# A change to a kernel

A Trainium2 kernel in raw Bass. Each change is traced through the code before it is run; then its result is given, and at the end why.

## The inputs

From the reference program:

~~~python
kernel_name = 'mk_decoder_postln_d1_seqx_r8_08af9e'
~~~

The reference program's inputs, by name, type and shape:

~~~text
x: float32 [2, 256, 512]
ctx_4096: float32 [2, 512, 512]
L0_attn_A_log: float32 [512, 16]
L0_attn_D: float32 [512]
L0_attn_x_proj_w: float32 [48, 512]
L0_attn_dt_proj_w: float32 [512, 16]
L0_attn_dt_proj_b: float32 [512]
L0_xattn_Wq: float32 [512, 4096]
L0_xattn_Wk: float32 [512, 1024]
L0_xattn_Wv: float32 [512, 1024]
L0_xattn_Wo: float32 [4096, 512]
L0_xattn_q_norm_w: float32 [128]
L0_xattn_k_norm_w: float32 [128]
L0_ffn_W_gate: float32 [512, 8]
L0_ffn_b_gate: float32 [8]
L0_ffn_W_e: float32 [8, 512, 512]
L0_ffn_b_e: float32 [8, 512]
~~~

## The kernel

This version passes the check below. Parts that the changes do not touch are left out, as marked.

~~~python
import concourse.bass as bass
from concourse import mybir
from contextlib import ExitStack
fp32 = mybir.dt.float32
fp16 = mybir.dt.float16
u32 = mybir.dt.uint32
ALU = mybir.AluOpType
ACT = mybir.ActivationFunctionType
AX = mybir.AxisListType
P = 128
NB, SX, SC, DM = 2, 256, 512, 512
NT = NB * SX
TT = NT // P
CT = NB * SC // P
HC = DM // P
NS, DTR = 16, 16
NCH = 4
NPC = NS // NCH
KVH, HD, GRP = 8, 128, 4
KX = SX
KL = SC + SX
KT = KL // P
SLOTS = GRP * TT
# ... lines 24 to 30 stand in the diff
    ctx = ExitStack()
    with ctx:
        def sb(name, shape, dt=fp32):
            return ctx.enter_context(nc.sbuf_tensor(name, shape, dt))
        def sem(name):
            return ctx.enter_context(nc.semaphore(name))
        class Arena:
            def __init__(self, name, kbytes):
                self.t, self.at, self.size = sb(name, [P, kbytes * 256]), 0, kbytes * 256
            def view(self, words, dt=fp32):
                v = self.t[:, self.at:self.at + words]
                self.at += words
                assert self.at <= self.size, (self.at, self.size)
                return v if dt == fp32 else v.bitcast(dt)
            def again(self):
                self.at = 0
        kTc = [sb(f"kTc_{s}", [P, KVH, NB * SC], fp16) for s in ("hi", "lo")]
        Vc = [sb(f"Vc_{s}", [P, CT, KVH * HD], fp16) for s in ("hi", "lo")]
        x1 = sb("x1", [P, TT, DM])
        ident = sb("ident", [P, P])
        ones = sb("ones", [P, 1])
        half = sb("half", [P, 8])
        dtb_s = sb("dtb_s", [P, HC])
        dsk_s = sb("dsk_s", [P, HC])
# ... lines 55 to 62 stand in the diff
        mx = sb("mx", [P, SLOTS])
        negb = sb("negb", [P, SLOTS])
        lsum = sb("lsum", [P, SLOTS])
# ... lines 66 to 68 left out
        wg_s = sb("wg_s", [P, HC, NE])
        bg_s = sb("bg_s", [P, NE])
        iot = sb("iot", [P, NE])
        RA = Arena("RA", 48)
        pc = [RA.view(PIECES * 256, fp16).rearrange("p (k n) -> p k n", k=PIECES) for _ in range(2)]
        RA.again()
        q = [RA.view(GRP * NT // 2, fp16).rearrange("p (h n) -> p h n", h=GRP) for _ in range(2)]
        sqq = RA.view(NT)
        pt = [[RA.view(KL // 2, fp16).rearrange("p (k n) -> p k n", k=KT) for _ in range(2)] for _ in range(2)]
        oT = [RA.view(GRP * NT // 2, fp16).rearrange("p (h n) -> p h n", h=GRP) for _ in range(2)]
# ... lines 79 to 102 stand in the diff
        xh = [RB.view(HC * NT // 2, fp16).rearrange("p (c t) -> p c t", c=HC) for _ in range(2)]
        wA = [RB.view(HC * DM // 2, fp16).rearrange("p (c n) -> p c n", c=HC) for _ in range(2)]
        wA_f = RB.view(HC * DM).rearrange("p (c n) -> p c n", c=HC)
        wB = [RB.view(HC * DM // 2, fp16).rearrange("p (c n) -> p c n", c=HC) for _ in range(2)]
# ... lines 107 to 130 stand in the diff
            "o_hi", "o_lo", "wo_mm", "wo_add", "q_mm", "q_hi", "q_sq", "q_lo", "ss_mm", "ss_read", "cq_done",
            "lg_mm", "lg_b", "lg_top", "lg_ix", "lg_f", "lg_eq", "lg_w", "f_mm", "z_done", "relu_done", "acc_done",
# ... lines 133 to 171 stand in the diff
            sp.dma_start(be_s, be.partition_broadcast(P)).then_inc(S["ld_be"], 16)
            with sp.Fori(1, KVH + NE // 2) as i:
                sp.wait_ge(S["a_split"], i)
                sp.dma_start(wA_f, wa[i]).then_inc(S["a_ld"], 16)
                sp.wait_ge(S["b_split"], i)
                sp.dma_start(wB_f, wb[i]).then_inc(S["b_ld"], 16)
            for t in range(TT):
                sp.wait_ge(S["ln_x"], 2 * TT + t + 1)
                sp.dma_start(out[t], x1[:, t, :]).then_inc(S["o_dma"], 16)
            sp.wait_ge(S["o_dma"], 16 * TT)
        @block.gpsimd
        def _(pool):
            pool.memset(ident[:, :], 0.0).then_inc(S["const_ready"], 1)
# ... lines 185 to 188 left out
            pool.memset(half[:, :], -0.5).then_inc(S["const_ready"], 1)
            for e in range(NE):
                pool.memset(iot[:, e:e + 1], float(e)).then_inc(S["const_ready"], 1)
            def waited():
                pool.sem_inc(S["pool_waited"], 1)
            def hi_lo(src, hi, lo, s_hi, n, s_lo):
# ... lines 195 to 225 stand in the diff
                f, w, ld, h, sp_ = ((wA_f, wA, "a_ld", "a_hi", "a_split"), (wB_f, wB, "b_ld", "b_hi", "b_split"))[s]
                if c == 0:
                    pool.wait_ge(S[ld], 16 * i + 16)
                    waited()
                pool.tensor_scalar(w[0][:, c, :], f[:, c, :], 1.0, 1.0, ALU.mult, ALU.mult).then_inc(S[h], 1)
                pool.wait_ge(S[h], 4 * i + c + 1)
                last = pool.tensor_tensor(w[1][:, c, :], f[:, c, :], w[0][:, c, :], ALU.subtract)
                if c == HC - 1:
                    last.then_inc(S[sp_], 1)
            def ln_rstd(k):
                pool.wait_ge(S["ln_mv"], TT * (k + 1))
                pool.tensor_scalar(rstd[:, :], mv[:, :, 1], LN_EPS, 1.0, ALU.add, ALU.mult).then_inc(S["ln_eps"], 1)
# ... lines 238 to 250 stand in the diff
                pool.tensor_tensor(cq[:, h, :], ssq[:, h, :], half[:, 0:TT], ALU.pow).then_inc(S["cq_done"], 1)
            for h in range(GRP - 1):
# ... lines 253 to 282 left out
            pool.wait_ge(S["wo_mm"], 4 * KVH)
            for c in range(HC):
                w_piece(1, KVH, c)
            with pool.Fori(1, NE // 2) as k:
                for c in range(HC):
                    w_piece(0, KVH + k, c, (S["f_mm"], 8 * k - 4) if c == 0 else None)
                for c in range(HC):
                    w_piece(1, KVH + k, c, (S["f_mm"], 8 * k) if c == 0 else None)
# ... lines 291 to 356 stand in the diff
                for blk in range(2):
                    k_square(j, blk)
# ... lines 359 to 361 left out
            def q_evac(g, h, first=False):
                n = 4 * g + h
                act.wait_ge(S["q_mm"], n + 1)
                act.activation(q[0][:, h, :], PG[:, :], ACT.Copy).then_inc(S["q_hi"], 1)
                if not (first and h == 0):
                    act.wait_ge(S["ss_mm"], n)
                act.activation(sqq, PG[:, :], ACT.Square).then_inc(S["q_sq"], 1)
            def slot(g, s, first=False, final=False):
# ... lines 370 to 380 left out
                act.activation(Pb[s % 4], PS[s % 2][:, 0:KL], ACT.Exp, scale=cq[:, h, t:t + 1],
                               bias=negb[:, s:s + 1], accum_out=lsum[:, s:s + 1]).then_inc(S["exp_done"], 1)
# ... lines 383 to 400 left out
            for s in range(3):
# ... lines 402 to 407 left out
                else:
                    act.wait_ge(S["pv_done"], n - 2)
                    act.activation(oT[0][:, 3, :], PO[:, :], ACT.Copy).then_inc(S["o_hi"], 1)
# ... lines 411 to 422 left out
            with act.Fori(1, NE // 2) as ep:
                for u in range(2):
                    for t in range(TT):
# ... lines 426 to 433 stand in the diff
            def step(ins):
# ... lines 435 to 514 stand in the diff
                for t in range(TT):
                    dve.wait_ge(S["ln_st"], TT * k + t + 1)
# ... lines 517 to 519 left out
                for t in range(TT):
                    dve.tensor_scalar(x1[:, t, :], x1[:, t, :], mv[:, t, 0:1], rstd[:, t:t + 1],
                                      ALU.subtract, ALU.mult).then_inc(S["ln_x"], 1)
            def xT_low(k):
# ... lines 524 to 538 stand in the diff
                    v_low(j, blk, *[Vx[w][:, t, 512 * blk:512 * blk + 512] for w in range(2)])
                    k_low(j, blk, *kd[blk])
            def q_low(g, h):
                dve.wait_ge(S["q_hi"], 4 * g + h + 1)
                dve.wait_ge(S["q_sq"], 4 * g + h + 1)
                dve.tensor_tensor(q[1][:, h, :], PG[:, :], q[0][:, h, :], ALU.subtract).then_inc(S["q_lo"], 1)
            def ss_evac(g, h):
                dve.wait_ge(S["ss_mm"], 4 * g + h + 1)
                dve.tensor_scalar(ssq[:, h, :], PG[:, 0:TT], HD * RMS_EPS, None, ALU.add).then_inc(S["ss_read"], 1)
            def pt_low(n, s):
                dve.wait_ge(S["pt_hi"], n - 1)
                dve.tensor_tensor(pt[s % 2][1], PTT[:, 0:KL].rearrange("p (k n) -> p k n", k=KT), pt[s % 2][0],
                                  ALU.subtract).then_inc(S["pt_lo"], 1)
            def o_low(n, h):
                dve.wait_ge(S["o_hi"], n)
                dve.tensor_tensor(oT[1][:, h, :], PO[:, :], oT[0][:, h, :], ALU.subtract).then_inc(S["o_lo"], 1)
# ... lines 555 to 601 left out
            for t in range(TT):
                wo_add(KVH - 1, t)
            dve.wait_ge(S["wo_add"], 4 * KVH)
# ... lines 605 to 611 stand in the diff
                    .then_inc(S["lg_b"], 1)
            for t in range(TT):
# ... lines 614 to 629 left out
            def bias(ep, u, t, first=False):
# ... lines 631 to 654 left out
            norm(2)
# ... lines 656 to 720 stand in the diff
                        if c == 0:
# ... lines 722 to 728 stand in the diff
                j = t + CT
                def srcx(a, c):
                    return xh[a][:, c, bass.ts(t, P)]
# ... lines 732 to 737 left out
            def q_job(g, h):
# ... lines 739 to 741 left out
                for w, a in PASS:
                    for c in range(HC):
                        last = pe.matmul(PG[:, :], wA[w][:, c, h * HD:(h + 1) * HD], xh[a][:, c, :],
# ... lines 745 to 747 left out
            def ss_job(g, h):
                pe.wait_ge(S["q_sq"], 4 * g + h + 1)
                pe.wait_ge(S["q_lo"], 4 * g + h + 1)
                for t in range(TT):
                    last = pe.matmul(PG[:, t:t + 1], sqq[:, t * P:(t + 1) * P], ones[:, :], start=True, stop=True)
                last.then_inc(S["ss_mm"], 1)
            def wo_job(g, t):
# ... lines 755 to 758 left out
                for a, w in PASS:
                    for h in range(GRP):
                        last = pe.matmul(PG[:, :], oT[a][:, h, t * P:(t + 1) * P], wB[w][:, h, :],
# ... lines 762 to 785 left out
            def values(g, s, n, first):
# ... lines 787 to 793 left out
                for w, a in PASS:
                    for k in range(KT):
                        v = Vc[w][:, b * 4 + k, bass.ts(g, HD)] if k < 4 else Vx[w][:, b * 2 + k - 4, bass.ts(g, HD)]
                        last = pe.matmul(PO[:, t * P:(t + 1) * P], v, pt[(s - 3) % 2][a][:, k, :],
# ... lines 798 to 800 left out
            def slot(g, s, first=False, final=False):
# ... lines 802 to 815 left out
                if not final:
                    if s in (9, 11, 13, 15):
# ... lines 818 to 824 left out
                            pe.wait_ge(S["ss_read"], 4 * g + 4 + h)
# ... lines 826 to 832 stand in the diff
                    pe.wait_ge(S["ss_read"], h)
# ... lines 834 to 848 left out
            for t in range(TT):
                pe.wait_ge(S["wo_add"], 4 * (KVH - 1) + t)
# ... lines 851 to 857 stand in the diff
                                     start=(c == 0), stop=(c == HC - 1))
                last.then_inc(S["lg_mm"], 1)
            pe.wait_ge(S["lg_b"], TT)
            pe.wait_ge(S["xT_lo"], 2 * HC)
            def expert(ep, u, first=False):
                pe.wait_ge(S[("a_split", "b_split")[u]], KVH + 1 + ep)
                w = (wA, wB)[u]
                for t in range(TT):
# ... lines 866 to 868 left out
                    for a, l in PASS:
                        for c in range(HC):
                            last = pe.matmul(fbank[t], xh[a][:, c, t * P:(t + 1) * P], w[l][:, c, :],
# ... lines 872 to 879 left out
def flat(a):
    return a.rearrange("p c t -> p (c t)")
def kernel(x, ctx_4096, L0_attn_A_log, L0_attn_D, L0_attn_x_proj_w, L0_attn_dt_proj_w, L0_attn_dt_proj_b,
# ... lines 883 to 889 left out
    def chunked(w, cols):
        w = a(w)
# ... lines 892 to 899 stand in the diff
    arrays = {
        "xT": a(x).reshape(NT, DM).T,
# ... lines 902 to 917 left out
    args = {k: nc.dram_tensor(k, v.shape, mybir.dt.from_np(v.dtype), kind="ExternalInput").ap() for k, v in arrays.items()}
    args["scratch"] = nc.dram_tensor("scratch", (2 * NS, NT), fp32).ap()
    args["out"] = nc.dram_tensor("out", (TT, P, DM), fp32, kind="ExternalOutput").ap()
# ... lines 921 to 923 left out
~~~

## The check

Each version is built for the chip and then run in the instruction-level simulator with its race detector on. The run must end, and the outputs must be finite and agree with the reference within bounds. A version can fail by a data race, a semaphore race, a deadlock, NaN or inf, wrong values, a read of memory that it has not written, or a refusal by the build. The simulator fills memory that was never written with NaN and refuses most reads of bytes that still belong to an earlier tile.

## Change 1, to the kernel above

~~~diff
--- before.py
+++ after.py
@@ -24,7 +24,8 @@
 NE = 8
 RMS_EPS, LN_EPS = 1e-6, 1e-5
 PIECES = 8 + CT + 8
-PC_K, PC_C, PC_V = 0, 8, 16
+PC_K, PC_V = 0, 12
+PC_C = (8, 16)
 SLOT_LD = 4
 def decoder_layer(nc, xT, pieces, wx, wdt, dtb, alog, dskip, qnw, knw, wa, wb,
                   wg, bg, be, scratch, out):
@@ -55,8 +56,9 @@
         A_s = sb("A_s", [P, HC * NS])
         qkw = sb("qkw", [P, 1])
         knw_s = sb("knw_s", [P, 1])
-        ssk = sb("ssk", [P, 2, 4])
-        rk = sb("rk", [P, 2, 4])
+        xd = sb("xd", [P, SX])
+        ssk = sb("ssk", [P, KVH])
+        rk = sb("rk", [P, KVH])
         lnst = sb("lnst", [P, TT, 6])
         mv = sb("mv", [P, TT, 2])
         rstd = sb("rstd", [P, TT])
@@ -79,24 +81,23 @@
         be_s = RA.view(NE * DM).rearrange("p (e n) -> p e n", e=NE)
         zb = [RA.view(DM) for _ in range(2)]
         rb = [RA.view(DM) for _ in range(2)]
-        RB = Arena("RB", 86)
+        RB = Arena("RB", 84)
         Bb = RB.view(NS * SX).rearrange("p (n t) -> p n t", n=NS)
         Cb = RB.view(NS * SX).rearrange("p (n t) -> p n t", n=NS)
         xT_s = RB.view(HC * NT).rearrange("p (c t) -> p c t", c=HC)
         dA = [RB.view(NPC * SX) for _ in range(2)]
         W = [RB.view(NPC * SX) for _ in range(NCH)]
         stg = [RB.view(DM) for _ in range(SLOT_LD)]
-        dt_s = RB.view(HC * NT).rearrange("p (c t) -> p c t", c=HC)
-        kn = RB.view(DM)
-        ksq = RB.view(DM)
-        u_s = RB.view(SX)
-        yt = RB.view(SX)
-        wdt_s, xp_s, wx_s = kn, ksq, yt[:, 0:HC * 48].rearrange("p (c r) -> p c r", c=HC)
+        dt_s = RB.view(NB * HC * SX).rearrange("p (j t) -> p j t", j=NB * HC)
+        kn = [RB.view(DM) for _ in range(2)]
+        u_s = Vc[1][:, CT - 1, 0:512].bitcast(fp32)
+        wdt_s, xp_s, wx_s = kn[0], kn[1], u_s[:, 0:HC * 48].rearrange("p (c r) -> p c r", c=HC)
         dA_all = RB.t[:, 2 * NS * SX + HC * NT:2 * NS * SX + HC * NT + 2 * NPC * SX]
-        W_all = RB.t[:, 2 * NS * SX + HC * NT + 2 * NPC * SX:2 * NS * SX + HC * NT + 2 * NPC * SX + NCH * NPC * SX]
-        sp_e = dA_all[:, 0:HC * NT].rearrange("p (c t) -> p c t", c=HC)
-        sp_l = W_all[:, 0:HC * NT].rearrange("p (c t) -> p c t", c=HC)
-        sp_u = W_all[:, HC * NT:2 * HC * NT].rearrange("p (c t) -> p c t", c=HC)
+        x1_all = x1[:, :, :].rearrange("p t n -> p (t n)")
+        HW = HC * SX
+        sp_e = [dA_all[:, 0:HW], x1_all[:, 0:HW]]
+        sp_l = [dA_all[:, HW:2 * HW], x1_all[:, HW:2 * HW]]
+        sp_u = [Vc[0][:, 4 + 2 * b:6 + 2 * b, :].rearrange("p k n -> p (k n)").bitcast(fp32) for b in range(NB)]
         RB.again()
         kTx = [RB.view(KVH * NT // 2, fp16).rearrange("p (h n) -> p h n", h=KVH) for _ in range(2)]
         Vx = [RB.view(TT * 512, fp16).rearrange("p (k n) -> p k n", k=TT) for _ in range(2)]
@@ -107,24 +108,28 @@
         wB_f = RB.view(HC * DM).rearrange("p (c n) -> p c n", c=HC)
         Pb_at = RB.at
         Pb = [RB.view(KL) for _ in range(4)]
+        RB.at = Pb_at
+        x2T = RB.view(HC * NT).rearrange("p (c t) -> p c t", c=HC)
         lgt, top, wsel, wtmp = (RB.view(TT * NE).rearrange("p (t e) -> p t e", t=TT) for _ in range(4))
         tix = RB.view(TT * NE, u32).rearrange("p (t e) -> p t e", t=TT)
         tixf = RB.view(TT * 2).rearrange("p (t e) -> p t e", t=TT)
-        x2T = RB.t[:, Pb_at:Pb_at + HC * NT].rearrange("p (c t) -> p c t", c=HC)
         def pb(name, banks):
             return ctx.enter_context(nc.psum_tensor(name, [P, banks * 512], fp32))
         PS = [pb("PS0", 2), pb("PS1", 2)]
         PTT, PO, PG = pb("PTT", 2), pb("PO", 1), pb("PG", 1)
-        kvp = [PS[0][:, 0:512], PS[0][:, 512:1024]]
-        ktp, yp, rp = PS[1][:, 0:512], PS[1][:, 512:768], PTT[:, 0:256]
+        kvp = [PS[0][:, 0:512], PS[0][:, 512:1024], PO[:, :], PG[:, :]]
+        ktp = [PS[1][:, 0:512], PS[1][:, 512:1024]]
+        yp = PTT[:, :].rearrange("p (t n) -> p t n", t=2)[:, :, 0:P]
+        dtp = [[PTT[:, c * SX:(c + 1) * SX] for c in range(HC)],
+               [PS[1][:, 512:768], PS[1][:, 768:1024], PG[:, 0:SX], PG[:, SX:2 * SX]]]
         four = [PO[:, :], PG[:, :], PTT[:, 0:512], PTT[:, 512:1024]]
         fbank = [PS[0][:, 0:512], PS[0][:, 512:1024], PS[1][:, 0:512], PS[1][:, 512:1024]]
         S = {n: sem(n) for n in (
             "ld_x", "ld_small", "ld_be", "const_ready", "xp_mm", "xp_sb", "bc_out", "dtl_mm", "sp_abs",
             "sp_exp", "sp_ln", "sp_v", "A_exp", "A_ready", "qkw_ready", "split_v", "split_p", "dt_ready",
             "split_hi_v", "split_hi_p",
-            "zero_ready", "u_ready", "dA_ready", "dBx_ready", "h_ready", "g_ready", "y_mm", "y_add", "y_ready",
-            "r_tr", "r_ev", "kv_mm", "k_sq", "k_ss", "rk_tmp", "k_r", "k_n", "k_tr", "k_hi", "k_lo", "v_hi", "v_lo",
+            "zero_ready", "xd_ready", "u_ready", "dA_ready", "dBx_ready", "h_ready", "g_ready", "pair_added", "y_mm",
+            "r_ev", "kv_mm", "k_sq", "rk_tmp", "k_r", "k_n", "k_tr", "k_hi", "k_lo", "v_hi", "v_lo",
             "ln_st", "ln_mv", "ln_eps", "ln_rstd", "ln_x", "xT_tr", "xT_hi", "xT_lo", "xT_f",
             "a_ld", "a_hi", "a_split", "b_ld", "b_hi", "b_split",
             "s_mm", "mx_done", "negb_done", "exp_done", "rl_done", "norm_done", "t_done", "pt_hi", "pt_lo", "pv_done",
@@ -133,39 +138,27 @@
             "o_dma", "pool_waited")}
         pc_ld = [sem(f"pc_ld{k}") for k in range(SLOT_LD)]
         bc_ld = [sem(f"bc_ld{c}") for c in range(NCH)]
-        N_SMALL = 10
+        N_SMALL = 9
         block = ctx.enter_context(nc.Block())
+        def bc_chunk(eng, b, c):
+            for dst, row in ((Bb, 0), (Cb, NS)):
+                src = scratch[row + c * NPC:row + (c + 1) * NPC, b * SX:(b + 1) * SX]
+                eng.dma_start(dst[:, c * NPC:(c + 1) * NPC, :], src.partition_broadcast(P)).then_inc(bc_ld[c], 16)
         @block.sync
         def _(sp):
             sp.dma_start(xT_s, xT.rearrange("(c p) t -> p c t", p=P)).then_inc(S["ld_x"], 16)
-            small = [(wx_s, wx.rearrange("(c p) r -> p c r", p=P)), (wdt_s[0:DTR, :], wdt), (dtb_s[:, :], dtb),
-                     (A_s[:, :], alog), (dsk_s[:, :], dskip), (qkw[:, :], qnw), (knw_s[:, :], knw)]
-            for dst, src in small:
-                sp.dma_start(dst, src).then_inc(S["ld_small"], 16)
             def piece(i, k):
                 sp.dma_start(stg[k], pieces[i * SLOT_LD + k, :, :]).then_inc(pc_ld[k], 16)
-            def bc(b):
-                for c in range(NCH):
-                    if b:
-                        sp.wait_ge(S["g_ready"], HC * NCH * b - NCH + c + 1)
-                    for dst, row in ((Bb, 0), (Cb, NS)):
-                        src = scratch[row + c * NPC:row + (c + 1) * NPC, b * SX:(b + 1) * SX]
-                        sp.dma_start(dst[:, c * NPC:(c + 1) * NPC, :], src.partition_broadcast(P)).then_inc(bc_ld[c], 16)
             for k in range(SLOT_LD):
                 piece(0, k)
-            sp.wait_ge(S["xp_sb"], 1)
-            sp.dma_start(scratch, xp_s[DTR:DTR + 2 * NS, :]).then_inc(S["bc_out"], 16)
-            sp.wait_ge(S["bc_out"], 16)
-            bc(0)
             with sp.Fori(1, PIECES // SLOT_LD) as i:
                 for k in range(SLOT_LD):
                     sp.wait_ge(S["split_v"] if k < 2 else S["split_p"], 2 * i - 1 + k % 2)
                     piece(i, k)
-            sp.dma_start(wg_s[:, :, :], wg.rearrange("(c p) e -> p c e", p=P)).then_inc(S["ld_small"], 16)
-            sp.dma_start(bg_s[:, :], bg.partition_broadcast(P)).then_inc(S["ld_small"], 16)
-            bc(1)
-            sp.wait_ge(S["r_ev"], NB * HC)
-            sp.wait_ge(S["y_ready"], NB * HC)
+            for c in range(NCH):
+                sp.wait_ge(S["g_ready"], HC * NCH - NCH + c + 1)
+                bc_chunk(sp, 1, c)
+            sp.wait_ge(S["r_ev"], NB * HC + 1)
             sp.dma_start(wA_f, wa[0]).then_inc(S["a_ld"], 16)
             sp.dma_start(wB_f, wb[0]).then_inc(S["b_ld"], 16)
             sp.wait_ge(S["kv_mm"], 4 * (CT + TT))
@@ -195,31 +188,49 @@
                 pool.tensor_scalar(hi, src, 1.0, 1.0, ALU.mult, ALU.mult).then_inc(s_hi, 1)
                 pool.wait_ge(s_hi, n + 1)
                 pool.tensor_tensor(lo, src, hi, ALU.subtract).then_inc(s_lo, 1)
-            for i in range(PIECES // SLOT_LD):
+            def split(i):
                 for k in (2, 3):
                     pool.wait_ge(pc_ld[k], 16 * i + 16)
                     hi_lo(stg[k], pc[0][:, i * SLOT_LD + k, :], pc[1][:, i * SLOT_LD + k, :],
                           S["split_hi_p"], 2 * i + k - 2, S["split_p"])
-            def rk_of(j, blk):
-                pool.wait_ge(S["k_ss"], 2 * j + blk + 2)
+            def rk_of(j):
+                pool.wait_ge(S["k_sq"], 2 * j + 2)
                 waited()
-                pool.tensor_scalar(rk[:, blk, :], ssk[:, blk, :], 1.0 / HD, RMS_EPS, ALU.mult, ALU.add)\
-                    .then_inc(S["rk_tmp"], 1)
-                pool.wait_ge(S["rk_tmp"], 2 * j + blk + 1)
-                pool.tensor_tensor(rk[:, blk, :], rk[:, blk, :], half[:, 0:4], ALU.pow).then_inc(S["k_r"], 1)
-            for b in range(NB):
-                with pool.Fori(0, HC) as i:
-                    j = i + HC * b
-                    for c in range(NCH):
-                        pool.wait_ge(bc_ld[c], 32 * (b + 1))
-                        if c == 0:
-                            pool.wait_ge(S["u_ready"], j + 1)
-                        pool.wait_ge(S["y_mm"], NCH * j + c + 1)
-                        ub = u_s.unsqueeze(1).broadcast_to([P, NPC, SX])
-                        pool.tensor_tensor(W[c].rearrange("p (n t) -> p n t", n=NPC), Bb[:, c * NPC:(c + 1) * NPC, :],
-                                           ub, ALU.mult).then_inc(S["dBx_ready"], 1)
-                        if c >= 1 and c < 3:
-                            rk_of(j, c - 1)
+                pool.tensor_scalar(rk[:, :], ssk[:, :], 1.0 / HD, RMS_EPS, ALU.mult, ALU.add).then_inc(S["rk_tmp"], 1)
+                pool.wait_ge(S["rk_tmp"], j + 1)
+                pool.tensor_tensor(rk[:, :], rk[:, :], half[:, :], ALU.pow).then_inc(S["k_r"], 1)
+            def scan_step(b, i, first=False):
+                j = i + HC * b
+                pool.tensor_tensor(u_s, dt_s[:, j, :], xT_s[:, i, b * SX:(b + 1) * SX], ALU.mult)\
+                    .then_inc(S["u_ready"], 1)
+                for c in range(NCH):
+                    pool.wait_ge(bc_ld[c], 32 * (b + 1))
+                    if c == 0:
+                        pool.wait_ge(S["u_ready"], j + 1)
+                    pool.wait_ge(S["pair_added"] if c % 2 == 0 else S["y_mm"], 2 * j + c // 2 + 1)
+                    ub = u_s.unsqueeze(1).broadcast_to([P, NPC, SX])
+                    pool.tensor_tensor(W[c].rearrange("p (n t) -> p n t", n=NPC), Bb[:, c * NPC:(c + 1) * NPC, :],
+                                       ub, ALU.mult).then_inc(S["dBx_ready"], 1)
+                    if c == 2:
+                        rk_of(j)
+                if first:
+                    split(3)
+                    split(4)
+                for c in (0, 2):
+                    pool.wait_ge(S["g_ready"], NCH * j + c + 2)
+                    pool.tensor_tensor(W[c + 1], W[c + 1], W[c], ALU.add).then_inc(S["pair_added"], 1)
+                    if first and c == 0:
+                        split(5)
+            for i in range(3):
+                split(i)
+            pool.sem_inc(S["pair_added"], 2)
+            pool.wait_ge(S["dt_ready"], 1)
+            scan_step(0, 0, first=True)
+            with pool.Fori(1, HC) as i:
+                scan_step(0, i)
+            pool.wait_ge(S["dt_ready"], 2)
+            with pool.Fori(0, HC) as i:
+                scan_step(1, i)
             def w_piece(s, i, c, free=None):
                 if free:
                     pool.wait_ge(*free)
@@ -238,13 +249,11 @@
                 pool.wait_ge(S["ln_eps"], k + 1)
                 pool.tensor_tensor(rstd[:, :], rstd[:, :], half[:, 0:TT], ALU.pow).then_inc(S["ln_rstd"], 1)
             ln_rstd(0)
-            pool.wait_ge(S["y_ready"], NB * HC)
-            pool.wait_ge(S["r_tr"], NB * HC)
+            pool.wait_ge(S["y_mm"], 2 * NB * HC + 2)
             for c in range(HC):
                 w_piece(0, 0, c)
             with pool.Fori(CT, CT + TT) as j:
-                for blk in range(2):
-                    rk_of(j, blk)
+                rk_of(j)
             def cq_of(n):
                 h = n[1]
                 pool.wait_ge(S["ss_read"], 4 * n[0] + h + 1)
@@ -291,66 +300,86 @@
             ln_rstd(2)
         @block.scalar
         def _(act):
+            small = [(wx_s, wx.rearrange("(c p) r -> p c r", p=P)), (wdt_s[0:DTR, :], wdt), (dtb_s[:, :], dtb),
+                     (A_s[:, :], alog), (dsk_s[:, :], dskip), (qkw[:, :], qnw), (knw_s[:, :], knw),
+                     (wg_s[:, :, :], wg.rearrange("(c p) e -> p c e", p=P)), (bg_s[:, :], bg.partition_broadcast(P))]
+            assert len(small) == N_SMALL
+            for dst, src in small:
+                act.dma_start(dst, src).then_inc(S["ld_small"], 16)
             act.wait_ge(S["xp_mm"], 1)
             act.activation(xp_s[0:48, :], PS[1][0:48, 512:1024], ACT.Copy).then_inc(S["xp_sb"], 1)
-            act.wait_ge(S["ld_small"], 16 * 7)
+            act.wait_ge(S["xp_sb"], 1)
+            act.dma_start(scratch, xp_s[DTR:DTR + 2 * NS, :]).then_inc(S["bc_out"], 16)
+            act.wait_ge(S["ld_small"], 16 * N_SMALL)
             act.activation(A_s[:, :], A_s[:, :], ACT.Exp).then_inc(S["A_exp"], 1)
-            for c in range(HC):
-                act.wait_ge(S["dtl_mm"], c + 1)
-                act.activation(dt_s[:, c, :], four[c], ACT.Abs, bias=dtb_s[:, c:c + 1]).then_inc(S["sp_abs"], 1)
-            act.wait_ge(S["sp_abs"], HC)
-            act.activation(sp_e, dt_s, ACT.Exp, scale=-1.0).then_inc(S["sp_exp"], 1)
-            act.wait_ge(S["sp_exp"], 1)
-            act.activation(sp_l, sp_e, ACT.Ln, bias=1.0).then_inc(S["sp_ln"], 1)
-            act.wait_ge(S["dt_ready"], 1)
+            for b in range(NB):
+                act.wait_ge(S["dtl_mm"], HC * (b + 1))
+                for c in range(HC):
+                    act.activation(dt_s[:, HC * b + c, :], dtp[b][c], ACT.Abs, bias=dtb_s[:, c:c + 1])\
+                        .then_inc(S["sp_abs"], 1)
+                if b == 0:
+                    act.wait_ge(S["bc_out"], 16)
+                    for c in range(NCH):
+                        bc_chunk(act, 0, c)
+                act.wait_ge(S["sp_abs"], HC * (b + 1))
+                act.activation(sp_e[b], flat(dt_s[:, HC * b:HC * b + HC, :]), ACT.Exp, scale=-1.0)\
+                    .then_inc(S["sp_exp"], 1)
+            for b in range(NB):
+                act.wait_ge(S["sp_exp"], b + 1)
+                act.activation(sp_l[b], sp_e[b], ACT.Ln, bias=1.0).then_inc(S["sp_ln"], 1)
             act.wait_ge(S["A_ready"], 1)
             act.wait_ge(S["zero_ready"], 2)
-            def exps(i, b, c):
-                j = i + HC * b
+            def exps(j, c):
+                i = j[1]
+                j = j[0]
                 act.wait_ge(S["h_ready"], NCH * j + c + 1)
                 for n in range(NPC):
-                    last = act.activation(dA[c % 2][:, n * SX + 1:(n + 1) * SX], dt_s[:, i, b * SX + 1:(b + 1) * SX],
+                    last = act.activation(dA[c % 2][:, n * SX + 1:(n + 1) * SX], dt_s[:, j, 1:SX],
                                           ACT.Exp, scale=A_s[:, bass.ds(i * NS + c * NPC + n, 1)])
                 last.then_inc(S["dA_ready"], 1)
             def k_square(j, blk):
                 act.wait_ge(S["kv_mm"], 4 * j + blk + 1)
-                act.wait_ge(S["k_ss"], 2 * j + blk + 1)
-                act.activation(ksq, kvp[blk], ACT.Square).then_inc(S["k_sq"], 1)
+                act.wait_ge(S["k_tr"], 2 * j + blk + 1)
+                for h in range(4):
+                    last = act.activation(kn[blk][:, h * HD:(h + 1) * HD], kvp[blk][:, h * HD:(h + 1) * HD], ACT.Square,
+                                          accum_out=ssk[:, 4 * blk + h:4 * blk + h + 1])
+                last.then_inc(S["k_sq"], 1)
             def k_high(j, blk, dst):
-                act.wait_ge(S["k_tr"], 2 * j + blk + 2)
-                act.activation(dst, ktp.rearrange("p (h t) -> p h t", h=4), ACT.Copy, scale=qkw[:, 0:1])\
+                act.wait_ge(S["k_tr"], 2 * j + blk + 3)
+                act.activation(dst, ktp[blk].rearrange("p (h t) -> p h t", h=4), ACT.Copy, scale=qkw[:, 0:1])\
                     .then_inc(S["k_hi"], 1)
             def v_high(j, blk, dst):
                 act.wait_ge(S["kv_mm"], 4 * j + 2 + blk + 1)
-                act.activation(dst, kvp[blk], ACT.Copy).then_inc(S["v_hi"], 1)
-            act.wait_ge(S["bc_out"], 16)
-            act.wait_ge(S["qkw_ready"], 1)
+                act.activation(dst, kvp[2 + blk], ACT.Copy).then_inc(S["v_hi"], 1)
+            act.wait_ge(S["qkw_ready"], 2)
+            act.wait_ge(S["dt_ready"], 1)
             for b in range(NB):
+                if b:
+                    act.wait_ge(S["dt_ready"], 2)
                 with act.Fori(0, HC) as i:
                     j = i + HC * b
                     kd = [kTc[0][:, 4 * k:4 * k + 4, bass.ts(j, P)] for k in range(2)]
                     vd = [Vc[0][:, j, 512 * k:512 * k + 512] for k in range(2)]
-                    exps(i, b, 0)
-                    exps(i, b, 1)
+                    act.activation(xd[:, :], xT_s[:, i, b * SX:(b + 1) * SX], ACT.Copy, scale=dsk_s[:, bass.ds(i, 1)])\
+                        .then_inc(S["xd_ready"], 1)
+                    exps((j, i), 0)
+                    exps((j, i), 1)
                     k_square(j, 0)
-                    exps(i, b, 2)
+                    exps((j, i), 2)
                     k_square(j, 1)
-                    exps(i, b, 3)
+                    exps((j, i), 3)
                     v_high(j, 0, vd[0])
+                    v_high(j, 1, vd[1])
                     k_high(j, 0, kd[0])
                     k_high(j, 1, kd[1])
-                    v_high(j, 1, vd[1])
-                    act.wait_ge(S["r_tr"], j + 1)
-                    act.activation(x1[:, 2 * b:2 * b + 2, bass.ts(i, P)], rp.rearrange("p (t c) -> p t c", t=2),
-                                   ACT.Copy).then_inc(S["r_ev"], 1)
+                    act.wait_ge(S["y_mm"], 2 * j + 4)
+                    act.activation(x1[:, 2 * b:2 * b + 2, bass.ts(i, P)], yp, ACT.Copy).then_inc(S["r_ev"], 1)
             def xT_high(k, wide):
                 for c in range(HC):
                     act.wait_ge(S["xT_tr"], HC * k + c + 1)
                     if wide:
                         act.activation(x2T[:, c, :], four[c], ACT.Copy).then_inc(S["xT_f"], 1)
                     act.activation(xh[0][:, c, :], four[c], ACT.Copy).then_inc(S["xT_hi"], 1)
-            act.wait_ge(S["y_ready"], NB * HC)
-            act.wait_ge(S["dBx_ready"], NB * HC * NCH)
             xT_high(0, False)
             with act.Fori(0, TT) as t:
                 j = t + CT
@@ -426,8 +455,18 @@
                         relu(ep, u, t)
         @block.vector
         def _(dve):
-            dve.wait_ge(S["ld_small"], 16 * 7)
+            def split(i, k):
+                dve.wait_ge(pc_ld[k], 16 * i + 16)
+                dve.tensor_copy(pc[0][:, i * SLOT_LD + k, :], stg[k]).then_inc(S["split_hi_v"], 1)
+                dve.wait_ge(S["split_hi_v"], 2 * i + k + 1)
+                dve.tensor_tensor(pc[1][:, i * SLOT_LD + k, :], stg[k], pc[0][:, i * SLOT_LD + k, :], ALU.subtract)\
+                    .then_inc(S["split_v"], 1)
+            dve.wait_ge(S["ld_small"], 16 * N_SMALL)
             dve.tensor_tensor(qkw[:, :], qkw[:, :], knw_s[:, :], ALU.mult).then_inc(S["qkw_ready"], 1)
+            dve.tensor_scalar(dsk_s[:, :], dsk_s[:, :], 1.0, None, ALU.add).then_inc(S["qkw_ready"], 1)
+            for i in range(2):
+                split(i, 0)
+                split(i, 1)
             dve.wait_ge(S["A_exp"], 1)
             dve.tensor_scalar(A_s[:, :], A_s[:, :], -1.0, None, ALU.mult).then_inc(S["A_ready"], 1)
             v = [0]
@@ -435,80 +474,73 @@
                 v[0] += 1
                 ins.then_inc(S["sp_v"], 1)
                 dve.wait_ge(S["sp_v"], v[0])
-            dve.wait_ge(S["sp_exp"], 1)
-            step(dve.tensor_scalar(sp_u, sp_e, 1.0, None, ALU.add))
-            step(dve.scalar_tensor_tensor(flat(dt_s), flat(sp_u), -1.0, flat(sp_e), ALU.add, ALU.subtract))
-            step(dve.reciprocal(sp_u, sp_u))
-            step(dve.tensor_tensor(dt_s, dt_s, sp_u, ALU.mult))
-            dve.wait_ge(S["sp_ln"], 1)
-            step(dve.tensor_tensor(sp_l, sp_l, dt_s, ALU.subtract))
-            for c in range(HC):
-                last = dve.tensor_scalar(dt_s[:, c, :], four[c], dtb_s[:, c:c + 1], 0.0, ALU.add, ALU.max)
-            step(last)
-            dve.tensor_tensor(dt_s, dt_s, sp_l, ALU.add).then_inc(S["dt_ready"], 1)
-            dve.wait_ge(S["sp_ln"], 1)
-            dve.wait_ge(S["dt_ready"], 1)
-            for k in range(2):
-                z = dA[k].rearrange("p (n t) -> p n t", n=NPC)[:, :, 0:1]
-                dve.memset(z, 0.0).then_inc(S["zero_ready"], 1)
-            dve.sem_inc(S["y_mm"], NCH)
-            dve.sem_inc(S["h_ready"], 2)
-            def split(i, k):
-                dve.wait_ge(pc_ld[k], 16 * i + 16)
-                dve.tensor_copy(pc[0][:, i * SLOT_LD + k, :], stg[k]).then_inc(S["split_hi_v"], 1)
-                dve.wait_ge(S["split_hi_v"], 2 * i + k + 1)
-                dve.tensor_tensor(pc[1][:, i * SLOT_LD + k, :], stg[k], pc[0][:, i * SLOT_LD + k, :], ALU.subtract)\
-                    .then_inc(S["split_v"], 1)
-            with dve.Fori(0, PIECES // SLOT_LD) as i:
-                split(i, 0)
-                split(i, 1)
-            def k_sums(j, blk):
-                dve.wait_ge(S["k_sq"], 2 * j + blk + 1)
-                dve.tensor_reduce(ssk[:, blk, :], ksq.rearrange("p (h d) -> p h d", h=4), AX.X, ALU.add)\
-                    .then_inc(S["k_ss"], 1)
-            def k_norm(j, blk, first=False):
-                dve.wait_ge(S["k_r"], 2 * j + blk + 1)
-                dve.wait_ge(S["k_tr"], 2 * j + blk + 1)
-                dve.tensor_tensor(kn.rearrange("p (h d) -> p h d", h=4), kvp[blk].rearrange("p (h d) -> p h d", h=4),
-                                  rk[:, blk, :].unsqueeze(2).broadcast_to([P, 4, HD]), ALU.mult).then_inc(S["k_n"], 1)
+            for b in range(NB):
+                e, l, u = sp_e[b], sp_l[b], sp_u[b]
+                d = flat(dt_s[:, HC * b:HC * b + HC, :])
+                dve.wait_ge(S["sp_exp"], b + 1)
+                step(dve.tensor_scalar(u, e, 1.0, None, ALU.add))
+                step(dve.scalar_tensor_tensor(d, u, -1.0, e, ALU.add, ALU.subtract))
+                step(dve.reciprocal(u, u))
+                step(dve.tensor_tensor(d, d, u, ALU.mult))
+                if b == 0:
+                    split(2, 0)
+                    split(2, 1)
+                dve.wait_ge(S["sp_ln"], b + 1)
+                step(dve.tensor_tensor(l, l, d, ALU.subtract))
+                for c in range(HC):
+                    last = dve.tensor_scalar(dt_s[:, HC * b + c, :], dtp[b][c], dtb_s[:, c:c + 1], 0.0, ALU.add, ALU.max)
+                step(last)
+                dve.tensor_tensor(d, d, l, ALU.add).then_inc(S["dt_ready"], 1)
+                if b == 0:
+                    dve.wait_ge(S["dt_ready"], 1)
+                    for k in range(2):
+                        z = dA[k].rearrange("p (n t) -> p n t", n=NPC)[:, :, 0:1]
+                        dve.memset(z, 0.0).then_inc(S["zero_ready"], 1)
+                    dve.sem_inc(S["h_ready"], 2)
+            def k_norm(j, blk):
+                dve.wait_ge(S["k_r"], j + 1)
+                dve.tensor_tensor(kn[blk].rearrange("p (h d) -> p h d", h=4), kvp[blk].rearrange("p (h d) -> p h d", h=4),
+                                  rk[:, 4 * blk:4 * blk + 4].unsqueeze(2).broadcast_to([P, 4, HD]), ALU.mult).then_inc(S["k_n"], 1)
             def k_low(j, blk, hi, lo):
                 dve.wait_ge(S["k_hi"], 2 * j + blk + 1)
-                dve.scalar_tensor_tensor(lo, ktp.rearrange("p (h t) -> p h t", h=4), qkw[:, 0:1], hi,
+                dve.scalar_tensor_tensor(lo, ktp[blk].rearrange("p (h t) -> p h t", h=4), qkw[:, 0:1], hi,
                                          ALU.mult, ALU.subtract).then_inc(S["k_lo"], 1)
             def v_low(j, blk, hi, lo):
                 dve.wait_ge(S["v_hi"], 2 * j + blk + 1)
-                dve.tensor_tensor(lo, kvp[blk], hi, ALU.subtract).then_inc(S["v_lo"], 1)
-            for b in range(NB):
-                with dve.Fori(0, HC) as i:
-                    j = i + HC * b
-                    kd = [[kTc[w][:, 4 * k:4 * k + 4, bass.ts(j, P)] for w in range(2)] for k in range(2)]
-                    vd = [[Vc[w][:, j, 512 * k:512 * k + 512] for w in range(2)] for k in range(2)]
-                    def scan(c):
-                        dve.wait_ge(S["dA_ready"], NCH * j + c + 1)
-                        dve.wait_ge(S["dBx_ready"], NCH * j + c + 1)
-                        dve.tensor_tensor_scan(W[c], dA[c % 2], W[c], 0.0, ALU.mult, ALU.add).then_inc(S["h_ready"], 1)
-                        dve.wait_ge(S["h_ready"], NCH * j + c + 3)
-                        dve.tensor_tensor(W[c], W[c], Cb[:, c * NPC:(c + 1) * NPC, :].rearrange("p n t -> p (n t)"),
-                                          ALU.mult).then_inc(S["g_ready"], 1)
-                    xs = xT_s[:, i, b * SX:(b + 1) * SX]
-                    dve.tensor_tensor(u_s, dt_s[:, i, b * SX:(b + 1) * SX], xs, ALU.mult).then_inc(S["u_ready"], 1)
-                    scan(0)
-                    scan(1)
-                    k_sums(j, 0)
-                    scan(2)
-                    k_sums(j, 1)
-                    k_norm(j, 0)
-                    scan(3)
-                    v_low(j, 0, *vd[0])
-                    k_low(j, 0, *kd[0])
-                    k_norm(j, 1)
-                    dve.wait_ge(S["y_mm"], NCH * j + 2 * NCH)
-                    dve.scalar_tensor_tensor(yt, xs, dsk_s[:, bass.ds(i, 1)], yp, ALU.mult, ALU.add)\
-                        .then_inc(S["y_add"], 1)
-                    dve.wait_ge(S["y_add"], j + 1)
-                    dve.tensor_tensor(yt, yt, xs, ALU.add).then_inc(S["y_ready"], 1)
-                    k_low(j, 1, *kd[1])
-                    v_low(j, 1, *vd[1])
+                dve.tensor_tensor(lo, kvp[2 + blk], hi, ALU.subtract).then_inc(S["v_lo"], 1)
+            def scan_step(b, i, first=False):
+                j = i + HC * b
+                kd = [[kTc[w][:, 4 * k:4 * k + 4, bass.ts(j, P)] for w in range(2)] for k in range(2)]
+                vd = [[Vc[w][:, j, 512 * k:512 * k + 512] for w in range(2)] for k in range(2)]
+                def scan(c):
+                    dve.wait_ge(S["dA_ready"], NCH * j + c + 1)
+                    dve.wait_ge(S["dBx_ready"], NCH * j + c + 1)
+                    dve.tensor_tensor_scan(W[c], dA[c % 2], W[c], 0.0, ALU.mult, ALU.add).then_inc(S["h_ready"], 1)
+                    dve.wait_ge(S["h_ready"], NCH * j + c + 3)
+                    dve.tensor_tensor(W[c], W[c], Cb[:, c * NPC:(c + 1) * NPC, :].rearrange("p n t -> p (n t)"),
+                                      ALU.mult).then_inc(S["g_ready"], 1)
+                def splits(g):
+                    if first:
+                        split(g, 0)
+                        split(g, 1)
+                scan(0)
+                scan(1)
+                splits(3)
+                scan(2)
+                splits(4)
+                k_norm(j, 0)
+                k_norm(j, 1)
+                scan(3)
+                splits(5)
+                v_low(j, 0, *vd[0])
+                v_low(j, 1, *vd[1])
+                k_low(j, 0, *kd[0])
+                k_low(j, 1, *kd[1])
+            scan_step(0, 0, first=True)
+            with dve.Fori(1, HC) as i:
+                scan_step(0, i)
+            with dve.Fori(0, HC) as i:
+                scan_step(1, i)
             def norm(k):
                 for t in range(TT):
                     dve.bn_stats(lnst[:, t, :], x1[:, t, :]).then_inc(S["ln_st"], 1)
@@ -524,15 +556,12 @@
                 for c in range(HC):
                     dve.wait_ge(S["xT_hi"], HC * k + c + 1)
                     dve.tensor_tensor(xh[1][:, c, :], four[c], xh[0][:, c, :], ALU.subtract).then_inc(S["xT_lo"], 1)
-            dve.wait_ge(S["r_ev"], NB * HC)
+            dve.wait_ge(S["r_ev"], NB * HC + 1)
             norm(0)
-            dve.wait_ge(S["dBx_ready"], NB * HC * NCH)
             xT_low(0)
             with dve.Fori(0, TT) as t:
                 j = t + CT
                 kd = [[kTx[w][:, 4 * k:4 * k + 4, bass.ts(t, P)] for w in range(2)] for k in range(2)]
-                k_sums(j, 0)
-                k_sums(j, 1)
                 k_norm(j, 0)
                 k_norm(j, 1)
                 for blk in range(2):
@@ -605,7 +634,6 @@
             norm(1)
             xT_low(1)
             dve.wait_ge(S["const_ready"], 4 + NE)
-            dve.wait_ge(S["ld_small"], 16 * 9)
             for t in range(TT):
                 dve.wait_ge(S["lg_mm"], TT)
                 dve.tensor_tensor(lgt[:, t, :], fbank[0][:, t * NE:(t + 1) * NE], bg_s[:, :], ALU.add)\
@@ -656,65 +684,72 @@
         @block.tensor
         def _(pe):
             pe.wait_ge(S["ld_x"], 16)
-            pe.wait_ge(S["ld_small"], 16 * 7)
+            pe.wait_ge(S["ld_small"], 16 * N_SMALL)
             for c in range(HC):
                 last = pe.matmul(PS[1][0:48, 512:1024], wx_s[:, c, :], xT_s[:, c, :], start=(c == 0), stop=(c == HC - 1))
             last.then_inc(S["xp_mm"], 1)
             pe.wait_ge(S["xp_sb"], 1)
-            for c in range(HC):
-                pe.matmul(four[c], wdt_s[0:DTR, c * P:(c + 1) * P], xp_s[0:DTR, :], start=True, stop=True)\
-                    .then_inc(S["dtl_mm"], 1)
+            for b in range(NB):
+                for c in range(HC):
+                    pe.matmul(dtp[b][c], wdt_s[0:DTR, c * P:(c + 1) * P], xp_s[0:DTR, b * SX:(b + 1) * SX],
+                              start=True, stop=True).then_inc(S["dtl_mm"], 1)
             pe.wait_ge(S["const_ready"], 2)
-            pe.wait_ge(S["dt_ready"], 1)
             PASS = ((0, 0), (0, 1), (1, 0))
             def kv_block(j, blk, src, w0):
                 if blk < 2:
-                    pe.wait_ge(S["v_lo"], 2 * j + blk + 1)
+                    pe.wait_ge(S["k_n"], 2 * j + blk + 1)
                 else:
-                    pe.wait_ge(S["k_n"], 2 * j + blk - 1)
+                    pe.wait_ge(S["v_lo"], 2 * j + blk - 1)
                 m = 0
                 for a, w in PASS:
                     for c in range(HC):
-                        last = pe.matmul(kvp[blk % 2], src(a, c), pc[w][:, w0 + c, :], start=(m == 0), stop=(m == 11))
+                        last = pe.matmul(kvp[blk], src(a, c), pc[w][:, w0 + c, :], start=(m == 0), stop=(m == 11))
                         m += 1
                 last.then_inc(S["kv_mm"], 1)
             def k_transpose(j, blk):
-                pe.wait_ge(S["k_n"], 2 * j + blk + 1)
+                pe.wait_ge(S["k_n"], 2 * j + blk + 3)
                 pe.wait_ge(S["k_lo"], 2 * j + blk + 1)
                 for h in range(4):
-                    last = pe.transpose(ktp[:, h * P:(h + 1) * P], kn[:, h * P:(h + 1) * P], ident[:, :])
+                    last = pe.transpose(ktp[blk][:, h * P:(h + 1) * P], kn[blk][:, h * P:(h + 1) * P], ident[:, :])
                 last.then_inc(S["k_tr"], 1)
-            def y_sum(j, c):
-                pe.wait_ge(S["g_ready"], NCH * j + c + 1)
-                for n in range(NPC):
-                    last = pe.matmul(yp, ident[:, :], W[c][:, n * SX:(n + 1) * SX], start=(c == 0 and n == 0),
-                                     stop=(c == NCH - 1 and n == NPC - 1))
+            def y_sum(b, i, pair):
+                j = i + HC * b
+                if pair == 0:
+                    pe.wait_ge(S["xd_ready"], j + 1)
+                    pe.wait_ge(S["r_ev"], j + 1)
+                    for t in range(2):
+                        pe.matmul(yp[:, t, :], xd[:, t * P:(t + 1) * P], ident[:, :], start=True, stop=False)
+                pe.wait_ge(S["pair_added"], 2 * j + pair + 3)
+                for t in range(2):
+                    for n in range(NPC):
+                        at = n * SX + t * P
+                        last = pe.matmul(yp[:, t, :], W[2 * pair + 1][:, at:at + P], ident[:, :], start=False,
+                                         stop=(pair == 1 and n == NPC - 1))
                 last.then_inc(S["y_mm"], 1)
             pe.sem_inc(S["v_lo"], 2)
-            pe.sem_inc(S["k_lo"], 1)
-            pe.sem_inc(S["k_tr"], 1)
-            pe.sem_inc(S["k_ss"], 1)
-            pe.wait_ge(S["split_v"], PIECES // 2)
-            pe.wait_ge(S["split_p"], PIECES // 2)
+            pe.sem_inc(S["k_lo"], 2)
+            pe.sem_inc(S["k_tr"], 2)
+            pe.sem_inc(S["k_n"], 2)
+            pe.sem_inc(S["y_mm"], 2)
+            pe.sem_inc(S["r_ev"], 1)
             for b in range(NB):
                 with pe.Fori(0, HC) as i:
                     j = i + HC * b
                     def src(a, c):
-                        return pc[a][:, PC_C + j, c * P:(c + 1) * P]
+                        return pc[a][:, PC_C[b] + j, c * P:(c + 1) * P]
+                    def splits(groups):
+                        pe.wait_ge(S["split_v"], 2 * groups)
+                        pe.wait_ge(S["split_p"], 2 * groups)
+                    splits((3, 6)[b])
                     kv_block(j, 0, src, PC_K)
                     kv_block(j, 1, src, PC_K + 4)
-                    y_sum(j, 0)
-                    y_sum(j, 1)
+                    splits((5, 6)[b])
                     kv_block(j, 2, src, PC_V)
                     k_transpose(j, 0)
-                    y_sum(j, 2)
+                    kv_block(j, 3, src, PC_V + 4)
                     k_transpose(j, 1)
-                    y_sum(j, 3)
-                    kv_block(j, 3, src, PC_V + 4)
-                    pe.wait_ge(S["y_ready"], j + 1)
-                    for t in range(2):
-                        last = pe.transpose(rp[:, t * P:(t + 1) * P], yt[:, t * P:(t + 1) * P], ident[:, :])
-                    last.then_inc(S["r_tr"], 1)
+                    y_sum(b, i, 0)
+                    y_sum(b, i, 1)
             def xT_transpose(k):
                 for c in range(HC):
                     for t in range(TT):
@@ -722,7 +757,7 @@
                             pe.wait_ge(S["ln_x"], TT * k + t + 1)
                         last = pe.transpose(four[c][:, t * P:(t + 1) * P], x1[:, t, c * P:(c + 1) * P], ident[:, :])
                     last.then_inc(S["xT_tr"], 1)
-            pe.wait_ge(S["r_ev"], NB * HC)
+            pe.wait_ge(S["r_ev"], NB * HC + 1)
             xT_transpose(0)
             pe.wait_ge(S["xT_lo"], HC)
             with pe.Fori(0, TT) as t:
@@ -826,7 +861,7 @@
                         q_job(g + 1, h)
                     if s in (10, 12, 14):
                         ss_job(g + 1, (s - 10) // 2)
-            pe.wait_ge(S["k_lo"], 2 * (CT + TT) + 1)
+            pe.wait_ge(S["k_lo"], 2 * (CT + TT) + 2)
             pe.wait_ge(S["v_lo"], 2 * (CT + TT) + 2)
             for h in range(GRP):
                 if h:
@@ -851,7 +886,6 @@
                 wo_job(KVH - 1, t)
             xT_transpose(1)
             pe.wait_ge(S["xT_f"], HC)
-            pe.wait_ge(S["ld_small"], 16 * 9)
             for t in range(TT):
                 for c in range(HC):
                     last = pe.matmul(fbank[0][:, t * NE:(t + 1) * NE], x2T[:, c, t * P:(t + 1) * P], wg_s[:, c, :],
@@ -892,8 +926,9 @@
         return w.reshape(HC, P, -1, cols).transpose(2, 1, 0, 3)
     wk, wv = chunked(L0_xattn_Wk, DM), chunked(L0_xattn_Wv, DM)
     ctx_t = a(ctx_4096).reshape(CT, P, HC, P).transpose(0, 3, 2, 1)
-    pieces = np.concatenate([wk.transpose(0, 2, 1, 3).reshape(8, P, DM), ctx_t.reshape(CT, P, DM),
-                             wv.transpose(0, 2, 1, 3).reshape(8, P, DM)])
+    ctx_t = ctx_t.reshape(CT, P, DM)
+    pieces = np.concatenate([wk.transpose(0, 2, 1, 3).reshape(8, P, DM), ctx_t[:CT // 2],
+                             wv.transpose(0, 2, 1, 3).reshape(8, P, DM), ctx_t[CT // 2:]])
     wq = chunked(L0_xattn_Wq, GRP * HD)
     wo = a(L0_xattn_Wo).reshape(KVH, GRP, HD, DM).transpose(0, 2, 1, 3)
     we = a(L0_ffn_W_e).reshape(NE, HC, P, DM).transpose(0, 2, 1, 3)
~~~

### Trace

1. Hunks in order.
- Constants: `PC_V = 12`, `PC_C = (8, 16)`.
- Tiles: `xd` added; `ssk` and `rk` become `[P, KVH]`.
- Arena: RB is 84 KB; `dt_s` is laid out by j; `kn` has two buffers. `u_s` sits in `Vc[1]` row 7. `sp_e/sp_l` sit in dA and x1, `sp_u` in `Vc[0]` rows 4..7. The `lgt` group moves into the Pb range.
- PSUM: `kvp` has four banks, `ktp` two, `yp` is in PTT, `dtp` in PTT, PS1 and PG.
- Semaphores: `xd_ready` and `pair_added` added; `k_ss`, `y_add`, `y_ready` and `r_tr` gone.
- SP: small loads and batch 0 broadcasts leave for ACT.
- Pool: computes u, adds W pairs, interleaves splits.
- ACT: softplus per batch, squares with `accum_out`, xd, `x1` eviction from `yp`.
- DVE: splits interleaved, `k_sums` and the y additions removed.
- PE: new `kv_block` waits, transposing `y_sum`. Host: new piece order.

2. Space in RB, 84*256 = 21504 words. First layout: 4096+4096+2048+2048+4096+2048+2048+1024 = 21504. Second layout up to Pb: 4096+4096+2048+2048+2048+2048+2048 = 18432, then Pb 3072 gives 21504. `x2T` ends at 20480 and the small tiles at 20648. Both fit exactly or with room. `xd` adds 1 KiB outside and RB gives back 2 KiB.

3. Pieces. wk is 0..7, first context half 8..11, wv 12..19, second half 20..23. `PC_C[b] + j` gives 8..11 for j 0..3 and 20..23 for j 4..7. `splits(3)` covers pieces 0..11 and `splits(5)` covers 12..19. Indices agree.

4. Do the interleaved splits deadlock? DVE does groups 0, 1, then 2 inside softplus; Pool does 0..2 before its scan. SP `piece(3,3)` needs split_p 6, which is met. DVE step 0: scan 0, scan 1, then split(3). Pool issues dBx 0, 1, 2, then `rk_of(0)` waits k_sq 2. That needs kv_mm 2, and PE needs only `splits(3)`. ACT `exps` c=2 needs h_ready 3 = 2 + scan 0. Pool then does dBx 3 and splits 3 and 4. DVE split(4) needs piece(4,0) and (4,1), gated by split_v 7 and 8, its own group 3. Piece(4,2) needs split_p 7 from Pool split(3), and piece(5,0) needs split_v 9 from DVE split(4). Pool split(5) follows g_ready 2. No cycle.

5. W ring. `pair_added` starts at 2. dBx c=0 waits 2j+1, which is pair 0 of step j-1 (2+2(j-1)+1). c=2 waits 2j+2. c=1 and c=3 wait y_mm 2j+1 and 2j+2, the reads of W[1] and W[3] by `y_sum(j-1)`. PE waits pair_added 2j+pair+3: j=0 gives 3 and 4, j=3 gives 9 and 10, j=7 gives 17 and 18; these are exactly that step's adds. The adds wait g_ready 4j+2 and 4j+4. Pool's end wait is 18 = 2+16.

6. `u_s` is `Vc[1][:, 7, 0:512]`, 256 fp32. Does a v write hit it early? Only `v_low(7, 0)` writes those bytes, after `scan(3)` waited dBx_ready 32, the last u read. Rewriting u at j+1 follows Pool's g_ready wait, which implies the dBx reads finished. `wx_s` there was read before `xp_mm`, ahead of dt_ready 1.

7. Softplus buffers. `sp_l[0]` is in dA; the memset waits dt_ready 1 and `exps` waits zero_ready 2. `sp_e[1]/sp_l[1]` fill x1. Could ACT's j=0 eviction overwrite `sp_l[1]` while DVE still reads it? Eviction waits y_mm 4, then pair_added 4, then g_ready, from DVE scans that stand after both softplus batches. The Trainium skill states VectorE is a strict FIFO and that the next op waits for the pipe to empty; the earlier read therefore ends before the scan signals. `sp_u` lies in `Vc[0]` rows 4..7, first written by `v_high` at j=4, behind dt_ready 2.

8. PSUM. dtp[0] is PTT; dtp[1] is PS1's second bank and PG. PE overwrites PS1's second bank after xp_sb. With `pe.wait_ge(S["dt_ready"], 1)` removed, could `kv_block(0,3)` hit PG during softplus? Its own wait, v_lo 2, is pre-met. Before it in PE order stands `k_transpose(0,0)`, waiting k_n 3, the first `k_norm`, later than all softplus on DVE. That also covers `ktp[1]`. `y_sum` comes later still, so PTT is safe. `kv_block(0,2)` uses PO, untouched so far. ACT reading dtp[1] beside DVE reading dtp[0] uses different banks.

9. Accumulation in `yp`. The Trainium skill says a start clears bits over the whole bank; `yp[:, 0]` and `yp[:, 1]` are in different PTT banks, so neither start disturbs the other. The matmul against `ident` yields the token-by-channel transpose. `xd` holds x*(D+1), ordered by qkw_ready 2, replacing D*x + y + x.

10. K chain. `k_square(j, blk)` waits k_tr 2j+blk+1, the transpose of j-1 for that buffer. `rk_of(j)` waits k_sq 2j+2; reuse of rk follows k_n through k_tr. `kv_block` 0/1 waits k_n 2j+blk+1, and 2/3 waits v_lo 2j+1 or 2j+2; with seeds of 2 each names the same bank's last reader. `ktp[blk]` reuse waits k_lo 2j+blk+1. Final k_lo is 2*12+2 = 26, as written. kn[0] and kn[1] held wdt and xp; the first square follows kv_mm 1, after the dtl matmuls, and kn[1] is also behind bc_out.

11. Seeded semaphores. `r_ev` is raised by PE once and by ACT after each y_mm. The PE seed precedes any y matmul, so no wait is met by alternative increments. k_n, k_lo and v_lo are likewise seeded before kv_mm can rise. `bc_ld[c]` reaches 32 from ACT DMAs; SP's pair is issued only behind g_ready 13..16, then reaches 64.

12. Batch 1 broadcast overwrites Bb/Cb chunk c after g_ready of j=3 chunk c, past both readers. `xd` reuse follows ACT's own y_mm 2j+4 wait. `yp` reuse waits r_ev j+1.

13. Phase change. SP loads wA_f over W[0..1] after r_ev 9. Pool writes wA over dA after y_mm 18. xh over `xT_s` follows xT_tr, from ln_x, from r_ev 9. `xT_transpose(0)` writes PO and PG after ln_x, which follows `v_low(7,*)` on DVE. q jobs in PG follow v_lo 26. The second loop's PE and ACT bodies are partly left out; its visible waits count consistently.

14. No fault was found on the printed lines. The riskiest access is `kv_block(0, 3)` into PG over dtp[1], closed by `pe.wait_ge(S["k_n"], 2 * j + blk + 3)` in the preceding transpose. The next is x1 as softplus scratch, closed by the y_mm wait. The forecast is a pass.

Verdict before the run: it passes the check (chance of passing: 83 in 100).

### Result

The version passed the check.

## Why change 1 passed

A near version failed with a data race:

~~~text
PsumBankConflict: PSUM bank conflict (core 0): Activation READ(PTT) and the earlier PE WRITE(PTT) both use PSUM bank 4, partitions 0-31, and nothing orders them: the earlier instruction is PE instruction #6 and engine Activation is only synchronized with PE instructions through #5.
Prior Instruction I-3164 :  PE Matmult out=[dt.float32@PTT_set+256:[[1024, 128], [1, 256]]] in=[dt.float32@RB_set+20992:[[21504, 16], [1, 256]], dt.float32@RB_set+20608:[[21504, 16], [1, 128]]] start_tensor_calc=True stop_tensor_calc=True tile_size=(32, 128) tile_position=(0, 0)  update:S[dtl_mm]++1
[cut]
~~~

From that version to this one:

~~~diff
--- before.py
+++ after.py
@@ -314,6 +314,6 @@
             act.activation(A_s[:, :], A_s[:, :], ACT.Exp).then_inc(S["A_exp"], 1)
             for b in range(NB):
+                act.wait_ge(S["dtl_mm"], HC * (b + 1))
                 for c in range(HC):
-                    act.wait_ge(S["dtl_mm"], HC * b + c + 1)
                     act.activation(dt_s[:, HC * b + c, :], dtp[b][c], ACT.Abs, bias=dtb_s[:, c:c + 1])\
                         .then_inc(S["sp_abs"], 1)
@@ -927,6 +927,7 @@
     wk, wv = chunked(L0_xattn_Wk, DM), chunked(L0_xattn_Wv, DM)
     ctx_t = a(ctx_4096).reshape(CT, P, HC, P).transpose(0, 3, 2, 1)
-    pieces = np.concatenate([wk.transpose(0, 2, 1, 3).reshape(8, P, DM), ctx_t.reshape(CT, P, DM),
-                             wv.transpose(0, 2, 1, 3).reshape(8, P, DM)])
+    ctx_t = ctx_t.reshape(CT, P, DM)
+    pieces = np.concatenate([wk.transpose(0, 2, 1, 3).reshape(8, P, DM), ctx_t[:CT // 2],
+                             wv.transpose(0, 2, 1, 3).reshape(8, P, DM), ctx_t[CT // 2:]])
     wq = chunked(L0_xattn_Wq, GRP * HD)
     wo = a(L0_xattn_Wo).reshape(KVH, GRP, HD, DM).transpose(0, 2, 1, 3)
~~~

In batch 0, `dtp[0]` puts four 256-word tiles in PTT's two banks: c = 0 and 1 share one, c = 2 and 3 the other. A completed matmul for c = 0 therefore does not free the bank for reading while the c = 1 matmul may still write it.

The near version waited `HC * b + c + 1` before each Abs activation. Its message names the PE write at `PTT_set+256`, which is c = 1. PE instruction #6 was unordered with an Activation read of PTT, while Activation was synchronized only through #5. The read is likely that of c = 0.

This version places `act.wait_ge(S["dtl_mm"], HC * (b + 1))` before the four reads. The wait is for 4 in batch 0 and 8 in batch 1, so all writers of the batch's banks are done. The batch 1 matmuls may run beside the batch 0 reads, because `dtp[1]` lies in PS1's second bank and PG, not in PTT.

The deciding rule is in the Trainium skill's PSUM page, and the message agrees: order engines by bank and quadrant, not by address. In the kernel before the change each `four[c]` was a whole bank, so its wait of `c + 1` was enough.

On a chip. No chip run of this version is shown, and a pass in the simulator leaves that open.

The trace in hindsight. The forecast was right. Step 8 came nearest: it kept PTT, PS1 and PG apart across batches and closed the later PG reuse. It never examined `dtl_mm` or the two tiles sharing a bank within one batch, which is the risk that the near run exposed.

Step 7's "the next op waits for the pipe to empty" is too strong: the VectorE page adds that a next op which is not held starts earlier. The order there rests on the in-order queue. The other counts recompute correctly, among them 21504 words, `pair_added` 17 and 18 at j = 7, and `k_lo` 26. Step 13 rested partly on left-out loop bodies. The pass settles the doubts about deadlock and buffer reuse for the simulator only.

To carry over. When a change packs several matmul outputs into one PSUM bank and quadrant, check that each reader on another engine waits for the last matmul into that bank and quadrant that does not itself wait for the reader, not only for the one that wrote its own columns.
